# A change to a kernel

A Trainium2 kernel in raw Bass. Each change is traced through the code before it is run; then its result is given, and at the end why.

## The inputs

The reference program's inputs, by name, type and shape:

~~~text
L0_attn_x: float32 [4, 1024, 256]
L0_attn_in_proj_w: float32 [2176, 256]
L0_attn_conv_w: float32 [1024, 1, 4]
L0_attn_conv_b: float32 [1024]
L0_attn_A_param: float32 [16, 64, 64]
L0_attn_ln_w: float32 [1024]
L0_attn_ln_b: float32 [1024]
L0_attn_out_proj_w: float32 [256, 1024]
L0_ffn_router_weight: float32 [16, 256]
L0_ffn_e_bias: float32 [16]
L0_ffn_gate_w: float32 [16, 128, 256]
L0_ffn_up_w: float32 [16, 128, 256]
L0_ffn_down_w: float32 [16, 256, 128]
L0_ffn_sh_gate_w: float32 [256, 256]
L0_ffn_sh_up_w: float32 [256, 256]
L0_ffn_sh_down_w: float32 [256, 256]
~~~

## The kernel

This version passes the check below. Parts that the changes do not touch are left out, as marked.

~~~python
from contextlib import ExitStack
import concourse.bass as bass
from concourse import mybir
P = 128
D = 256
KT = D // P
TOK = 4096
TILE = 512
SUB = TILE // P
NT = TOK // TILE
E = 16
SH = 2
# ... lines 13 to 15 left out
NB = TOK // P
# ... lines 17 to 25 left out
XQ = 4
# ... lines 27 to 40 left out
DI = 1024
CT = DI // P
NST = 64
HALF = P // 2
TAPS = 4
BATCH = 4
PAIRS = DI // 2
# ... lines 48 to 57 left out
def pairs_of_tiles(eng, body):
    for par in range(2):
        body(par, par)
    with eng.Fori(1, NT // 2 - 1) as i:
        for par in range(2):
            body(i * 2 + par, par)
    for par in range(2):
        body(NT - 2 + par, par)
def more(t, ahead):
    return not isinstance(t, int) or t + ahead < NT
# ... lines 68 to 90 left out
def ffn_block(nc, ctx, whole, consts, label, src, dst, scratch, w, shared_sems, nth):
    ident, upper, ones_m = consts["ident"], consts["upper"], consts["ones"]
    def sb(name, shape, dt=F32):
        return ctx.enter_context(nc.sbuf_tensor(f"{label}_{name}", shape, dt))
# ... lines 95 to 107 left out
    wd = sb("wd", [P, NU, D])
    wr = sb("wr", [P, KT, E])
    xn = sb("xn", [P, NB, D])
    xin = sb("xin", [P, NT, SUB, D])
    xq = sb("xq", [P, XQ, SUB, D])
    gbuf = sb("gbuf", [P, GBUF, 4, D])
# ... lines 114 to 123 left out
    bn = sb("bn", [P, SUB, 6])
    mv = sb("mv", [P, NT, SUB, 2])
    var = sb("var", [P, NT, SUB])
    rstd = sb("rstd", [P, NT, SUB])
    nbias = sb("nbias", [P, NT, SUB])
# ... lines 129 to 156 left out
    small_in = sem("small_in")
# ... lines 158 to 160 left out
    x_in = sems("x_in", NT)
    q_in = sems("q_in", XQ)
    var_ready = sem("var_ready")
    rstd_ready = sem("rstd_ready")
    nbias_ready = sem("nbias_ready")
    xn_ready = sem("xn_ready")
    xT_in_psum = sem("xT_in_psum")
# ... lines 168 to 190 left out
    stored = sem("stored")
# ... lines 192 to 231 left out
    def _(sp):
# ... lines 233 to 239 left out
        def load_quad(g, q):
# ... lines 241 to 243 left out
            if load >= XQ:
                old = load - XQ
                og = max(i for i in range(NG) if quad_no(i, 0) <= old)
                sp.wait_ge(xT_in_psum, at_event["routed", (og, 2 * (old - quad_no(og, 0)) + 1)] + 1)
# ... lines 248 to 253 left out
        def store_tile(t):
# ... lines 255 to 257 left out
            sp.dma_start(dst_v[t], xin[:, t]).then_inc(stored, 16)
        sp.dma_start(wr[:], w["router"]).then_inc(small_in, 16)
        sp.dma_start(bias[:], w["e_bias"].partition_broadcast(P)).then_inc(small_in, 16)
        for t in range(NT):
            sp.dma_start(xin[:, t], src_v[t]).then_inc(x_in[t], 16)
# ... lines 263 to 291 left out
        for t in range(TILE0[1], NT):
            if t >= TILE0[2] or combine_at(1, SUB * (t - TILE0[1]) + SUB - 1) + 3 >= RP[2]:
                store_tile(t)
        sp.wait_ge(stored, 16 * NT)
    @block.gpsimd
    def _(pool):
        G = nc.gpsimd
# ... lines 299 to 308 left out
        def rstd_of(t):
            pool.wait_ge(var_ready, t + 1)
            G.tensor_tensor(rstd[:, t], var[:, t], half_neg[:], ALU.pow).then_inc(rstd_ready, 1)
# ... lines 312 to 315 left out
        def scatter(g, b):
            if REST_SCATTER[g] and b and b % REST_SCATTER[g] == 0:
                rest()
            for k in range(4):
                G.indirect_dma_start(xg[g], bass.IndirectOffsetOnAxis(ap=rows[g][:, b, k:k + 1], axis=0),
                                     xn[:, SUB * TILE0[g] + b, :], None, bounds_check=2 * RP[g] * P - 1,
# ... lines 322 to 357 left out
    def _(act):
        A = nc.scalar
        def normalize(t):
            act.wait_ge(x_in[t], 16)
            act.wait_ge(nbias_ready, t + 1)
            for s in range(SUB):
                A.activation(xn[:, t * SUB + s, :], xin[:, t, s, :], ACT.Identity, bias=nbias[:, t, s:s + 1],
                             scale=rstd[:, t, s:s + 1]).then_inc(xn_ready, 1)
        def take_xT(k):
            act.wait_ge(xT_in_psum, k + 1)
# ... lines 368 to 409 left out
    def _(dve):
        V = nc.vector
# ... lines 412 to 419 left out
        def statistics(t):
            new_chain()
            dve.wait_ge(x_in[t], 16)
            for s in range(SUB):
                link(V.bn_stats(bn[:, s, :], xin[:, t, s, :]))
            for s in range(SUB):
                link(V.bn_aggr(mv[:, t, s, :], bn[:, s, :]))
            V.tensor_scalar(var[:, t], mv[:, t, :, 1], LN_EPS, None, ALU.add).then_inc(var_ready, 1)
        def shift_of(t):
            dve.wait_ge(rstd_ready, t + 1)
# ... lines 430 to 437 left out
        def route_group_sums(g):
# ... lines 439 to 442 left out
            link(V.tensor_tensor(by_block(sc_of, g, E), by_block(score_of[g % 2], g, E),
                                 bias[:].unsqueeze(1).broadcast_to([P, GB[g], E]), ALU.add))
# ... lines 445 to 450 left out
            link(V.tensor_tensor(gsum, top1, mid1, ALU.add))
        def route_group_ranks(g):
# ... lines 453 to 455 left out
            link(V.tensor_copy(grank, later[:].unsqueeze(1).broadcast_to([P, GB[g], GROUPS])))
            for d in range(1, GROUPS):
                m = GROUPS - d
                link(V.tensor_tensor(beats[:, :, 0:m], gsum[:, :, 0:m], gsum[:, :, d:], ALU.is_ge))
                link(V.tensor_tensor(grank[:, :, d:], grank[:, :, d:], beats[:, :, 0:m], ALU.add))
# ... lines 461 to 463 left out
            link(V.copy_predicated(seek[:, :, 0:E].rearrange("p s (g c) -> p s g c", c=EPG),
                                   gmask.unsqueeze(3).broadcast_to([P, GB[g], GROUPS, EPG]), by_group(sc_of, g)))
# ... lines 466 to 481 left out
        def place_bases(g):
# ... lines 483 to 487 left out
            link(V.tensor_tensor_scan(run.rearrange("p e s -> p (e s)"), seg[g][:].rearrange("p e s -> p (e s)"),
                                      tot.rearrange("p e s -> p (e s)"), 0.0, ALU.mult, ALU.add))
            link(V.tensor_scalar(tiles[:, 0], run[:, :, GB[g] - 1], 1.0 / P, 63.5 / P, ALU.mult, ALU.add))
            link(V.tensor_scalar(tiles[:, 0], tiles[:, 0], ROUND, None, ALU.add))
            link(V.tensor_scalar(tiles[:, 0], tiles[:, 0], -ROUND, None, ALU.add))
            link(V.tensor_tensor_scan(tiles[:, 1], ones_m[:, 0:E], tiles[:, 0], 0.0, ALU.mult, ALU.add))
            link(V.tensor_tensor(tiles[:, 2], tiles[:, 1], tiles[:, 0], ALU.subtract))
            link(V.tensor_scalar(tiles[:, 2], tiles[:, 2], float(P), 1.0, ALU.mult, ALU.add))
            link(V.tensor_tensor(run, run, tot, ALU.subtract))
            link(V.tensor_tensor(run, run, tiles[:, 2].unsqueeze(2).broadcast_to([P, E, GB[g]]), ALU.add))
        def place_rows(g):
# ... lines 499 to 502 left out
            link(V.tensor_tensor(slot, by_block(counts_of, g, E), run, ALU.add))
# ... lines 504 to 507 left out
            link(V.tensor_scalar(s0.rearrange("p (s k) -> p s k", k=4), s8[:, :, 0:4], -1.0, None, ALU.add))
# ... lines 509 to 514 left out
        def name_tiles(g):
# ... lines 516 to 518 left out
            link(V.tensor_tensor(tiles[:, 3], tiles[:, 1], consts["row_no"][:, 0:1].broadcast_to([P, E]), ALU.is_le))
            link(V.tensor_reduce(e_of[:], tiles[:, 3], AX.X, ALU.add))
# ... lines 521 to 524 left out
        def route_weights(g):
# ... lines 526 to 528 left out
            link(V.tensor_reduce(tsum, wt, AX.X, ALU.add))
            link(V.tensor_scalar(tsum, tsum, 1e-20, None, ALU.add))
            link(V.reciprocal(tsum, tsum))
            link(V.tensor_scalar(tsum, tsum, 1.25, None, ALU.mult))
            V.tensor_tensor(wt, wt, tsum.unsqueeze(2).broadcast_to([P, GB[g], E]), ALU.mult).then_inc(weights_ready, 1)
            dve.wait_ge(weights_ready, g + 1)
        def order_weights(g, ks):
            new_chain()
            same, slot, s8 = by_block(tot_of, g, E), by_block(sc_of, g, E), by_block(s8_of, g, 8)
            for k in ks:
                link(V.tensor_tensor(same, slot, s8[:, :, k:k + 1].broadcast_to([P, GB[g], E]), ALU.is_equal))
                link(V.tensor_tensor(same, same, by_block(wt_of, g, E), ALU.mult))
                link(V.tensor_reduce(w4[g][:, :, k], same, AX.X, ALU.add))
# ... lines 542 to 552 left out
        def take_part(r, yy):
# ... lines 554 to 557 left out
            V.scalar_tensor_tensor(out=part, in0=y_ps[:, yy % 2], scalar=0.5, in1=part,
                                   op0=ALU.mult, op1=ALU.add).then_inc(part_out, 1)
        def combine(g, b):
# ... lines 561 to 566 left out
            for k in range(4):
                ins = V.scalar_tensor_tensor(out=xin[:, n // SUB, n % SUB, :], in0=gbuf[:, n % GBUF, k, :],
                                             scalar=w4[g][:, b, k:k + 1], in1=xin[:, n // SUB, n % SUB, :],
                                             op0=ALU.mult, op1=ALU.add)
# ... lines 571 to 595 left out
        dve.wait_ge(small_in, 32)
# ... lines 597 to 666 left out
    def _(pe):
        T = nc.tensor
        def turn_x(k):
            kind, n = EVENTS[k]
            if kind == "routed":
                load = quad_no(n[0], n[1] // 2)
                pe.wait_ge(q_in[load % XQ], 16 * (load // XQ + 1))
                of = [xq[:, load % XQ, 2 * (n[1] % 2) + s, :] for s in range(2)]
            else:
                pe.wait_ge(xn_ready, SUB * (n // 2 + 1))
                of = [xn[:, 2 * n + s, :] for s in range(2)]
# ... lines 678 to 682 left out
            for s in range(2):
                for d in range(KT):
                    c = (2 * d + s) * P
                    last = T.transpose(xT_ps[:, k % 2, c:c + P], of[s][:, d * P:(d + 1) * P], ident[:])
            last.then_inc(xT_in_psum, 1)
# ... lines 688 to 702 left out
        def weight(of, e):
            if isinstance(e, int):
                return of[:, e, :]
            return of[:, bass.ds(e + SH, 1), :].rearrange("p o c -> p (o c)")
# ... lines 707 to 729 left out
        def down(j, yy, experts):
# ... lines 731 to 740 left out
            for s in range(2):
                for i in units:
                    last = T.matmul(y_ps[:, yy % 2, s * D:(s + 1) * D], hT[:, i % 4, s * P:(s + 1) * P],
# ... lines 744 to 757 left out
        pe.wait_ge(small_in, 32)
# ... lines 759 to 797 left out
def attn_block(nc, ctx, whole, consts, label, src, dst, scratch, w, used):
    ident = consts["ident"]
    def sb(name, shape, dt=F32):
        return ctx.enter_context(nc.sbuf_tensor(f"{label}_{name}", shape, dt))
# ... lines 802 to 806 left out
    xu_ps = psum("xu_ps", [P, 2, TILE])
    zy_ps = psum("zy_ps", [P, 2, TILE])
    y_ps = psum("y_ps", [P, 2, TILE])
    xs = sb("xs", [P, 2, CT, TILE])
    win_hi = sb("win_hi", [P, KT, NCOL], F32R)
    win_lo = sb("win_lo", [P, KT, NCOL], F32R)
    wout = sb("wout", [P, CT, 2, D], F32R)
    taps = sb("taps", [P, CT, TAPS])
    vecs = sb("vecs", [P, 3, CT])
    bias_out = sb("bias_out", [P, D])
    rate = sb("rate", [P, 1])
    tab = sb("tab", [P, 4, P])
    chunk_decay = sb("chunk_decay", [P, 1])
    causal = sb("causal", [P, P], I32)
    flag_f = sb("flag_f", [P, 2])
# ... lines 822 to 828 stand in the diff
    rstd = sb("rstd", [P, SUB])
    xT_hi = sb("xT_hi", [P, 2, KT, TILE], F32R)
    xT_lo = sb("xT_lo", [P, 2, KT, TILE], F32R)
    bc = sb("bc", [P, 2, TILE])
    g = sb("g", [P, 3, TILE])
    g1_hi = sb("g1_hi", [P, 2, TILE], F32R)
    g1_lo = sb("g1_lo", [P, 2, TILE], F32R)
    c_twice = sb("c_twice", [P, 2, TILE], F32R)
    g23_hi = sb("g23_hi", [P, 2, TILE], F32R)
    g23_lo = sb("g23_lo", [P, 2, TILE], F32R)
    m_full = sb("m_full", [P, SUB, P])
    m_hi = sb("m_hi", [P, 2, SUB, P], F32R)
    m_lo = sb("m_lo", [P, 2, SUB, P], F32R)
# ... lines 842 to 847 left out
    tap0 = sb("tap0", [P, TILE])
    carry = sb("carry", [P, CT, TAPS - 1])
    X_hi = sb("X_hi", [P, DI], F32R)
    X_lo = sb("X_lo", [P, DI], F32R)
    S = sb("S", [P, DI])
    S_split = sb("S_split", [P, DI], F32R)
    sz = sb("sz", [P, DI])
    yn = sb("yn", [P, DI])
    ybn = sb("ybn", [P, 2, 6])
    ymv = sb("ymv", [P, 2])
    yvar = sb("yvar", [P, 1])
    yrstd = sb("yrstd", [P, 1])
    yneg = sb("yneg", [P, 1])
# ... lines 861 to 874 stand in the diff
        yn_in_psum ynT_hi_ready ynT_lo_ready out_in_psum out_added u_in_psum S_ready S_hi_ready S_lo_ready
        res_in res_biased stored chain pchain flag_sum flag_ready bias_in_psum
        gx_out gbc_out gbc_in gx_in gh_ready pair_done gchain""".split()
    s = {n: sem(n) for n in names}
    def after(eng, name, count):
        if not isinstance(count, int) or count > 0:
            eng.wait_ge(s[name], count)
    def settle(eng):
        eng.wait_ge(s["init_p"], INIT_P)
    src_v = src.rearrange("(s p) d -> p s d", p=P)
    dst_v = dst.rearrange("(s p) d -> p s d", p=P)
    HALF_COL = NCOL // 2
    PIECES = [(HALF_COL, NCOL), (0, HALF_COL)]
    SPLIT = [(0, 3 * P), (3 * P, HALF_COL)]
    stage = xs[:].rearrange("p a c t -> p (a c t)")
    win_raw = [stage[:, n * KT * HALF_COL:(n + 1) * KT * HALF_COL].rearrange("p (k c) -> p k c", k=KT) for n in range(2)]
    wout_raw = stage[:, KT * NCOL:KT * NCOL + CT * D].rearrange("p (c d) -> p c d", c=CT)
    xg = scratch["x_rows"]
    bcg = scratch["bc_rows"]
    INIT_P = 19
    block = ctx.enter_context(nc.Block())
    @block.sync
    def _(sp):
# ... lines 898 to 908 stand in the diff
        sp.dma_start(rate[0:HALF, :], w["A"][0, :].rearrange("(n o) -> n o", o=1)).then_inc(s["rate_in"], 16)
        sp.dma_start(rate[HALF:P, :], w["A"][0, :].rearrange("(n o) -> n o", o=1)).then_inc(s["rate_in"], 16)
        sp.dma_start(win_raw[1], w["in_proj"][:, :, PIECES[1][0]:PIECES[1][1]]).then_inc(s["w_in1"], 16)
        sp.dma_start(taps[:], w["conv_w"]).then_inc(s["small_in"], 16)
        for i, name in enumerate(("conv_b", "ln_w", "ln_b")):
            sp.dma_start(vecs[:, i, :], w[name]).then_inc(s["small_in"], 16)
        sp.dma_start(ga[:], w["A_pairs"]).then_inc(s["ga_in"], 16)
        sp.dma_start(S[:, 0:CT * NST].rearrange("p (j n) -> p j n", n=NST),
                     w["A"].rearrange("(j p) n -> p j n", p=P)).then_inc(s["a_in"], 16)
        sp.dma_start(sz[:, 0:NST], w["A"][0, :].partition_broadcast(P)).then_inc(s["a_in"], 16)
        sp.dma_start(wout_raw, w["out_proj"]).then_inc(s["w_out"], 16)
        for semaphore in used:
            sp.sem_clear(semaphore)
        load_x(1)
        sp.wait_ge(s["flag_ready"], 1)
        general = sp.value_load(flag[0:1, 0:1], min_val=0, max_val=1)
        def tile_of(v, t):
            if isinstance(t, int):
                return v[:, t * SUB:(t + 1) * SUB, :]
            return v[:, bass.ds(sp.snap(t * SUB), SUB), :]
        def keep_bc(t, par):
            settle(sp)
            with sp.If(general == 1):
# ... lines 932 to 947 stand in the diff
            for q in range(SUB):
                if isinstance(t, int):
                    chunks, kept, sent = SUB * t + q + 1, 16 * (t + 1), 16 * (SUB * t + q + 1)
                else:
                    chunks = sp.snap(SUB * t + q + 1)
                    kept, sent = sp.snap(16 * (t + 1)), sp.snap(16 * (SUB * t + q + 1))
                settle(sp)
                with sp.If(general == 1):
                    settle(sp)
                    sp.wait_ge(s["z_ready"], chunks)
                    sp.dma_start(xg.rearrange("(j p) t -> p j t", p=P),
                                 xs[:, par, :, q * P:(q + 1) * P]).then_inc(s["gx_out"], 16)
                    sp.wait_ge(s["gbc_out"], kept)
                    sp.dma_start(gbc, bcg[par][:, :, q * P:(q + 1) * P]).then_inc(s["gbc_in"], 16)
                    with sp.Fori(0, PAIRS) as pair:
                        for c in range(2):
                            if c == 0:
                                sp.wait_ge(s["gx_out"], sent)
                            sp.dma_start(gx[c * HALF:(c + 1) * HALF, :],
                                         xg[bass.ds(pair * 2 + c, 1), :].broadcast_to([HALF, P])).then_inc(s["gx_in"], 16)
                        sp.wait_ge(s["pair_done"], 1)
# ... lines 969 to 980 stand in the diff
    def _(pool):
        links = [0]
        def link(ins):
            links[0] += 1
            ins.then_inc(s["pchain"], 1)
            pool.wait_ge(s["pchain"], links[0])
        def new_chain():
            pool.sem_clear(s["pchain"])
            links[0] = 0
        G = nc.gpsimd
        made = [0]
        def make(ins):
            made[0] += 1
            ins.then_inc(s["init_p"], 1)
            pool.wait_ge(s["init_p"], made[0])
# ... lines 996 to 1010 left out
        make(G.affine_select(out=upper_twice[:].rearrange("p (i n) -> p i n", i=2),
                             in_=upper_twice[:].rearrange("p (i n) -> p i n", i=2), compare_op=ALU.not_equal, fill=1.0,
                             base=-HALF, pattern=[[0, 2], [-1, HALF]], channel_multiplier=1))
# ... lines 1014 to 1016 left out
        make(G.affine_select(out=causal[:], in_=causal[:], compare_op=ALU.is_ge, fill=0, base=0, pattern=[[1, P]],
                             channel_multiplier=-1))
        make(G.affine_select(out=pick[:, 0:1], in_=ones[:, 0:1], compare_op=ALU.is_ge, fill=0.0, base=HALF - 1,
                             pattern=[[0, 1]], channel_multiplier=-1))
        make(G.affine_select(out=pick[:, 1:2], in_=ones[:, 0:1], compare_op=ALU.is_ge, fill=0.0, base=-HALF,
                             pattern=[[0, 1]], channel_multiplier=1))
        def rstd_of(t):
            pool.wait_ge(s["var_ready"], t + 1)
            G.tensor_tensor(rstd[:], var[:], half_neg[:], ALU.pow).then_inc(s["rstd_ready"], 1)
        def scale_bc(t, par, parts=range(4)):
            pool.wait_ge(s["bc_copied"], 2 * (t + 1))
            for i in parts:
                k, n = ((0, P), (1, P), (0, HALF), (1, HALF))[i]
                to = g[0:n, i, :] if i < 3 else c_twice[0:HALF, par, :]
                G.tensor_tensor(to.rearrange("p (q t) -> p q t", q=SUB),
                                bc[0:n, k, :].rearrange("p (q t) -> p q t", q=SUB),
                                tab[0:n, i, :].unsqueeze(1).broadcast_to([n, SUB, P]), ALU.mult).then_inc(s["g_ready"], 1)
# ... lines 1034 to 1039 stand in the diff
            pool.wait_ge(s["raw_ready"], CT * t + j + 1)
            after(pool, "tap0_ready", CT * t + j)
            before = raw[:, j % 2, 0:TAPS - 1]
            end = raw[:, j % 2, TILE:TILE + TAPS - 1]
            if par == 0:
                link(G.tensor_tensor(carry[:, j, :], end, zeros[:], ALU.add))
                link(G.memset(before, 0.0))
            else:
                link(G.tensor_tensor(before, carry[:, j, :], zeros[:], ALU.add))
                link(G.tensor_copy(carry[:, j, :], end))
            if isinstance(t, int) and t == 0 and j % 2:
                pool.sem_inc(s["tap0_ready"], 1)
                return
            link(G.tensor_scalar(tap0[:], raw[:, j % 2, 0:TILE], taps[:, j, 0:1], None, ALU.mult))
            G.tensor_tensor(xs[:, par, j, :], xs[:, par, j, :], tap0[:], ALU.add).then_inc(s["tap0_ready"], 1)
        pool.wait_ge(s["init_a"], 1)
        G.tensor_scalar(rate[:], rate[:], -1.0, -MAX_RATE, ALU.mult, ALU.max).then_inc(s["rate_ready"], 1)
        rstd_of(0)
        a, b = SPLIT[0]
        pool.wait_ge(s["w_hi"], 2)
        G.tensor_tensor(win_lo[:, :, a:b], win_raw[1][:, :, 0:b - a], win_hi[:, :, a:b].bitcast(F32), ALU.subtract).then_inc(s["w_lo"], 1)
        rstd_of(1)
        pool.wait_ge(s["init_a"], 4)
        pool.wait_ge(s["small_in"], 64)
        pool.wait_ge(s["w_lo_v"], 2)
        for j in range(CT):
            first_tap(0, 0, j)
            if 1 <= j <= 4:
                scale_bc(0, 0, (j - 1,))
        rest_of_m(0, 0)
# ... lines 1070 to 1075 stand in the diff
            nx = 1 - par
            for q in range(SUB):
                c = SUB * t + q
                if more(t, 1):
                    first_tap(t + 1, nx, 2 * q + 1)
                with pool.If(general == 0):
                    pool.wait_ge(s["S_hi_ready"], c + 1)
                    G.tensor_tensor(S_split[0:HALF], S[0:HALF], S_split[0:HALF].bitcast(F32), ALU.subtract).then_inc(s["S_lo_ready"], 1)
                new_chain()
                settle(pool)
# ... lines 1086 to 1097 stand in the diff
                    first_tap(t + 1, nx, 2 * q + 2)
                if q == SUB - 1 and more(t, 2):
                    first_tap(t + 2, par, 0)
                if q == 1 and more(t, 2):
                    rstd_of(t + 2)
        pairs_of_tiles(pool, tile)
    @block.scalar
    def _(act):
        A = nc.scalar
        act.wait_ge(s["rate_in"], 32)
        A.activation(rate[:], rate[:], ACT.Exp).then_inc(s["init_a"], 1)
        act.wait_ge(s["rate_ready"], 1)
        act.wait_ge(s["init_p"], INIT_P)
        A.activation(tab[:], expo, ACT.Exp, scale=rate[:, 0:1]).then_inc(s["init_a"], 1)
        act.wait_ge(s["init_a"], 2)
        A.mul(tab[0:HALF, 0, HALF:P], ones[0:HALF, 0:HALF], 0.0).then_inc(s["init_a"], 1)
        A.activation(chunk_decay[:], rate[:], ACT.Exp, scale=float(P)).then_inc(s["init_a"], 1)
        for n, (a, b) in enumerate(PIECES):
            act.wait_ge(s[f"w_in{n}"], 16)
            A.copy(win_hi[:, :, a:b], win_raw[n]).then_inc(s["w_hi"], 1)
        def round_xT(t, par):
            act.wait_ge(s["xT_in_psum"], t + 1)
            A.copy(xT_hi[:, par], mm_ps[:]).then_inc(s["xT_hi_ready"], 1)
        def copy_bc(t, par, i):
            act.wait_ge(s["bc_in_psum"], 2 * t + i + 1)
            after(act, "g_ready", 4 * t)
# ... lines 1124 to 1136 left out
        def copy_xp(t, par, j):
            act.wait_ge(s["xp_in_psum"], CT * t + j + 1)
            after(act, "conv_done", CT * t + j - 1)
            A.copy(raw[:, j % 2, TAPS - 1:], mm_ps[:, j % 2, :])
            A.activation(xs[:, par, j, :], mm_ps[:, j % 2, :], ACT.Identity, bias=vecs[:, 0, j:j + 1],
                         scale=taps[:, j, TAPS - 1:TAPS]).then_inc(s["raw_ready"], 1)
# ... lines 1143 to 1145 left out
        def round_ynT(c):
            act.wait_ge(s["yn_in_psum"], c + 1)
            after(act, "out_in_psum", c)
            A.copy(ynT_hi[:].rearrange("p c t -> p (c t)"), zy_ps[:].rearrange("p b t -> p (b t)")).then_inc(s["ynT_hi_ready"], 1)
        def round_X(c):
            act.wait_ge(s["X_in_psum"], c + 1)
            after(act, "y_in_psum", c)
            A.copy(X_hi[:], xu_ps[:].rearrange("p b t -> p (b t)")).then_inc(s["X_hi_ready"], 1)
        def normalize_y(c):
            act.wait_ge(s["ynb_ready"], c + 1)
            A.activation(yn[:], yn[:], ACT.Identity, bias=ynb[:, 0:1], scale=yrstd[:, 0:1]).then_inc(s["yn_ready"], 1)
        def silu_z(c):
            act.wait_ge(s["z_in_psum"], c + 1)
            after(act, "y_gated", c)
            A.activation(sz[:], zy_ps[:].rearrange("p b t -> p (b t)"), ACT.Silu).then_inc(s["z_ready"], 1)
        round_xT(0, 0)
        act.wait_ge(s["ga_in"], 16)
        A.activation(ga[:], ga[:], ACT.Exp).then_inc(s["init_a"], 1)
        act.wait_ge(s["init_a"], 5)
        A.activation(ga[:], ga[:], ACT.Exp, scale=-1.0).then_inc(s["init_a"], 1)
        act.wait_ge(s["a_in"], 32)
        A.activation(sz[:, NST:2 * NST], sz[:, 0:NST], ACT.Exp).then_inc(s["init_a"], 1)
        for i in range(2):
            copy_bc(0, 0, i)
        act.wait_ge(s["small_in"], 64)
        act.wait_ge(s["w_lo"], 1)
        act.wait_ge(s["w_lo_v"], 2)
        copy_xp(0, 0, 0)
        copy_xp(0, 0, 1)
        for j in range(2, CT):
            if j == 2:
                act.wait_ge(s["bias_in_psum"], 1)
                A.copy(bias_out[:], y_ps[:, 0, 0:D]).then_inc(s["init_a"], 1)
            silu_x(0, 0, j - 2)
            copy_xp(0, 0, j)
            if j == 3:
                act.wait_ge(s["init_v"], 2)
                A.copy(wout[:, :, 0, :], wout_raw).then_inc(s["w_hi"], 1)
# ... lines 1184 to 1192 left out
        act.wait_ge(s["w_lo_v"], 3)
# ... lines 1194 to 1196 left out
        def tile(t, par):
            nx = 1 - par
            for q in range(SUB):
                c = SUB * t + q
                if not (isinstance(c, int) and c == 0):
                    round_ynT(c - 1)
                if more(t, 1):
                    copy_xp(t + 1, nx, 2 * q + 1)
                if q == 3 and more(t, 2):
                    round_xT(t + 2, par)
                with act.If(general == 0):
                    act.wait_ge(s["y_in_psum"], c + 1)
                    act.wait_ge(s["S_ready"], c + 1)
                    A.copy(S_split[:], S[:]).then_inc(s["S_hi_ready"], 1)
                if more(t, 1):
                    silu_x(t + 1, nx, 2 * q)
                    if q == 0:
                        with act.If(general == 1):
                            settle(act)
                            act.wait_ge(s["gbc_out"], 16 * (t + 1))
                            copy_bc(t + 1, nx, 0)
                        with act.Else():
                            settle(act)
                            copy_bc(t + 1, nx, 0)
                        copy_bc(t + 1, nx, 1)
                    if q == 1:
                        round_g(t + 1, nx)
                    if q == 2:
                        round_bo(t + 1, nx)
                if q < SUB - 1:
                    normalize_y(c)
                    if more(t, 1):
                        copy_xp(t + 1, nx, 2 * q + 2)
                        round_X(c + 1)
                        silu_z(c + 1)
                        silu_x(t + 1, nx, 2 * q + 1)
                        if q == 2:
                            round_m(t + 1, nx)
# ... lines 1235 to 1237 left out
                else:
                    if more(t, 1):
                        silu_x(t + 1, nx, 2 * q + 1)
                    if more(t, 2):
                        copy_xp(t + 2, par, 0)
                    normalize_y(c)
                    if more(t, 1):
# ... lines 1245 to 1247 left out
        round_ynT(SUB * NT - 1)
    @block.vector
    def _(dve):
        V = nc.vector
# ... lines 1252 to 1257 left out
            dve.sem_clear(s["chain"])
            links[0] = 0
        def statistics(t):
            new_chain()
            dve.wait_ge(s["x_in"], 16 * (t + 1))
            for i in range(SUB):
                link(V.bn_stats(bn[:, i, :], x_ln[:, i, :]))
            for i in range(SUB):
                link(V.bn_aggr(mv[:, i, :], bn[:, i, :]))
            V.tensor_scalar(var[:], mv[:, :, 1], LN_EPS, None, ALU.add).then_inc(s["var_ready"], 1)
        def normalize(t):
            dve.wait_ge(s["rstd_ready"], t + 1)
            after(dve, "xT_in_psum", t)
# ... lines 1271 to 1278 stand in the diff
        def rest_of_g(t, par):
            dve.wait_ge(s["g_hi_ready"], 4 * (t + 1))
            for i in range(3):
                gh_, gl_, n = ((g1_hi[:, par, :], g1_lo[:, par, :], P), (g23_hi[:, 0, :], g23_lo[:, 0, :], P),
                               (g23_hi[:, 1, :], g23_lo[:, 1, :], HALF))[i]
                V.tensor_tensor(gl_[0:n], g[0:n, i, :], gh_[0:n].bitcast(F32), ALU.subtract).then_inc(s["g_lo_ready"], 1)
        def rest_of_bo(t, par):
            dve.wait_ge(s["bo_hi_ready"], t + 1)
            V.tensor_tensor(bo_lo[:, par].rearrange("p q t -> p (q t)"), mm_ps[:, 0, :],
                            bo_hi[:, par].rearrange("p q t -> p (q t)").bitcast(F32), ALU.subtract).then_inc(s["bo_lo_ready"], 1)
        def mask_m(t, par):
            settle(dve)
            dve.wait_ge(s["m_in_psum"], t + 1)
            after(dve, "m_lo_ready", t)
            V.copy_predicated(m_full[:], causal[:].unsqueeze(1).broadcast_to([P, SUB, P]),
                              mm_ps[:, 1, :].rearrange("p (q t) -> p q t", q=SUB)).then_inc(s["m_masked"], 1)
        def convolve(t, par, j, since=1, to=TAPS - 1):
            new_chain()
            dve.wait_ge(s["tap0_ready"], CT * t + j + 1)
            acc = xs[:, par, j, :]
            if isinstance(t, int) and t == 0 and j % 2:
                since = 0
            for k in range(since, to):
                ins = V.scalar_tensor_tensor(out=acc, in0=raw[:, j % 2, k:k + TILE], scalar=taps[:, j, k:k + 1], in1=acc,
                                             op0=ALU.mult, op1=ALU.add)
                if k < TAPS - 2:
                    link(ins)
                else:
                    ins.then_inc(s["conv_done"], 1)
        def rest_of_ynT(c):
# ... lines 1309 to 1318 stand in the diff
        dve.wait_ge(s["w_hi"], 1)
        V.tensor_tensor(win_lo[:, :, a:b], win_raw[0], win_hi[:, :, a:b].bitcast(F32), ALU.subtract).then_inc(s["w_lo_v"], 1)
        rest_of_xT(0, 0)
        a, b = SPLIT[1]
        dve.wait_ge(s["w_hi"], 2)
        V.tensor_tensor(win_lo[:, :, a:b], win_raw[1][:, :, a:b], win_hi[:, :, a:b].bitcast(F32), ALU.subtract).then_inc(s["w_lo_v"], 1)
        new_chain()
        dve.wait_ge(s["a_in"], 32)
        link(V.tensor_tensor(S[:, 0:CT * NST].rearrange("p (j n) -> p j n", n=NST),
                             S[:, 0:CT * NST].rearrange("p (j n) -> p j n", n=NST),
                             sz[:, 0:NST].unsqueeze(1).broadcast_to([P, CT, NST]), ALU.not_equal))
        link(V.tensor_reduce(flag_f[:, 0:1], S[:, 0:CT * NST], AX.X, ALU.max))
        dve.wait_ge(s["init_a"], 7)
        link(V.tensor_scalar(sz[:, NST:2 * NST], sz[:, NST:2 * NST], MAX_RATE, None, ALU.is_gt))
        link(V.tensor_reduce(flag_f[:, 1:2], sz[:, NST:2 * NST], AX.X, ALU.max))
        V.tensor_tensor(flag_f[:, 0:1], flag_f[:, 0:1], flag_f[:, 1:2], ALU.add).then_inc(s["init_v"], 1)
# ... lines 1335 to 1338 left out
        for j in range(CT):
            if j == 2:
                dve.wait_ge(s["bias_in_psum"], 1)
                V.tensor_tensor(wout_raw, wout_raw, vecs[:, 1, :].unsqueeze(2).broadcast_to([P, CT, D]),
                                ALU.mult).then_inc(s["init_v"], 1)
            if j == 5:
                dve.wait_ge(s["w_hi"], 3)
                V.tensor_tensor(wout[:, :, 1, :], wout_raw, wout[:, :, 0, :].bitcast(F32), ALU.subtract).then_inc(s["w_lo_v"], 1)
# ... lines 1347 to 1354 left out
        def rest_of_X(c):
            dve.wait_ge(s["X_hi_ready"], c + 1)
            V.tensor_tensor(X_lo[:], xu_ps[:].rearrange("p b t -> p (b t)"), X_hi[:].bitcast(F32),
                            ALU.subtract).then_inc(s["X_lo_ready"], 1)
        rest_of_X(0)
        def statistics_y(c):
# ... lines 1361 to 1366 left out
            V.tensor_scalar(yvar[:], ymv[:, 1:2], LN_EPS, None, ALU.add).then_inc(s["yvar_ready"], 1)
        def tile(t, par):
            nx = 1 - par
            for q in range(SUB):
                c = SUB * t + q
                start = isinstance(c, int) and c == 0
# ... lines 1373 to 1375 left out
                with dve.If(general == 1):
# ... lines 1377 to 1384 left out
                    with dve.Fori(0, PAIRS) as pair:
# ... lines 1386 to 1390 left out
                        V.tensor_tensor_scan(gh, ga[:, bass.ds(pair, 1)].broadcast_to([P, P]), gx,
                                             gs[:, bass.ds(pair, 1)], ALU.mult, ALU.add).then_inc(s["gchain"], 1)
# ... lines 1393 to 1399 left out
                with dve.Else():
                    dve.wait_ge(s["u_in_psum"], c + 1)
                    after(dve, "S_lo_ready", c)
                    u = xu_ps[:].rearrange("p b t -> p (b t)")
                    if first:
                        V.tensor_copy(S[:], u).then_inc(s["S_ready"], 1)
                    else:
                        V.scalar_tensor_tensor(out=S[:], in0=S[:], scalar=chunk_decay[:, 0:1], in1=u,
                                               op0=ALU.mult, op1=ALU.add).then_inc(s["S_ready"], 1)
                if more(t, 1):
                    convolve(t + 1, nx, 2 * q)
                dve.wait_ge(s["y_in_psum"], c + 1)
                dve.wait_ge(s["z_ready"], c + 1)
                after(dve, "yn_in_psum", c)
                V.tensor_tensor(yn[:], y_ps[:].rearrange("p b t -> p (b t)"), sz[:], ALU.mult).then_inc(s["y_gated"], 1)
                if q < SUB - 1:
                    if q == 2 and more(t, 1):
                        rest_of_bo(t + 1, nx)
# ... lines 1418 to 1435 stand in the diff
                else:
# ... lines 1437 to 1449 stand in the diff
            nc.tensor.matmul(out, w_hi, x_hi, start=start, stop=False)
            nc.tensor.matmul(out, w_hi, x_lo, start=False, stop=False)
            return nc.tensor.matmul(out, w_lo, x_hi, start=False, stop=stop)
        def transpose_xn(t):
            pe.wait_ge(s["xn_ready"], SUB * (t + 1))
            after(pe, "raw_ready", CT * t)
            for k in range(KT):
                for i in range(SUB):
                    last = nc.tensor.transpose(mm_ps[:, k, i * P:(i + 1) * P], xn[:, i, k * P:(k + 1) * P], ident[:])
            last.then_inc(s["xT_in_psum"], 1)
        def project(out, col, par):
            for k in range(KT):
                last = product(out, win_hi[:, k, col:col + P], win_lo[:, k, col:col + P], xT_hi[:, par, k, :],
                               xT_lo[:, par, k, :], k == 0, k == KT - 1)
            return last
        def project_bc(t, par):
            for i, col in enumerate((COL_BC, COL_CB)):
                if isinstance(t, int) and t == 0:
# ... lines 1468 to 1474 left out
        def decays(t, par):
            pe.wait_ge(s["raw_ready"], CT * t + (CT if isinstance(t, int) and t == 0 else 6))
# ... lines 1477 to 1490 left out
        def transpose_yn(c):
            pe.wait_ge(s["z_ready"], min(c + 2, SUB * NT) if isinstance(c, int) else c + 2)
# ... lines 1493 to 1496 left out
        def project_out(c):
            pe.wait_ge(s["ynT_lo_ready"], c + 1)
            pe.wait_ge(s["S_ready"], min(c + 2, SUB * NT) if isinstance(c, int) else c + 2)
            for j in range(CT):
                for i in range(2):
                    nc.tensor.matmul(xu_ps[:, 0, 0:D], ynT_hi[:, j, :], wout[:, j, i, :], start=(j == 0 and i == 0), stop=False)
                last = nc.tensor.matmul(xu_ps[:, 0, 0:D], ynT_lo[:, j, :], wout[:, j, 0, :], start=False,
                                        stop=(j == CT - 1))
            last.then_inc(s["out_in_psum"], 1)
        def project_z(c, par, q, n):
            if n == 0:
                after(pe, "ynT_lo_ready", c - 1)
# ... lines 1509 to 1515 left out
        def transpose_x(t, c, par, q):
            if q == 0:
                pe.wait_ge(s["xs_ready"], CT * (t + 1))
            if isinstance(c, int) and c < 2:
                after(pe, "S_ready", c)
            for j in tuple(range(SUB, CT)) + tuple(range(SUB)):
                if j == 0 and not (isinstance(c, int) and c < 2):
                    pe.wait_ge(s["out_added"], c - 1)
                last = nc.tensor.transpose(xu_ps[:, j // SUB, (j % SUB) * P:(j % SUB + 1) * P],
# ... lines 1525 to 1528 left out
        pe.wait_ge(s["w_lo_v"], 1)
        project_bc(0, 0)
        pe.wait_ge(s["w_lo_v"], 2)
        pe.wait_ge(s["w_lo"], 1)
        project_x(0, 0, 0, "bc_copied", 1)
        project_x(0, 0, 1, "bc_copied", 2)
        pe.wait_ge(s["init_v"], 1)
        pe.wait_ge(s["init_p"], INIT_P)
        nc.tensor.matmul(zy_ps[:, 0, 0:1], consts["ones"][:], flag_f[:, 0:1], start=True, stop=True).then_inc(s["flag_sum"], 1)
        pe.wait_ge(s["w_out"], 16)
        pe.wait_ge(s["small_in"], 64)
        for j in range(CT):
            last = nc.tensor.matmul(y_ps[:, 0, 0:D], vecs[:, 2, j:j + 1].broadcast_to([P, P]), wout_raw[:, j, :],
# ... lines 1542 to 1555 left out
        pe.wait_ge(s["init_a"], 8)
        pe.wait_ge(s["w_lo_v"], 3)
        general = pe.value_load(flag[0:1, 0:1], min_val=0, max_val=1)
        def tile(t, par):
            nx = 1 - par
            for q in range(SUB):
                c = SUB * t + q
                start = isinstance(c, int) and c == 0
# ... lines 1564 to 1567 left out
                with pe.If(general == 1):
                    nc.tensor.matmul(xu_ps[:, 0, 0:2], ident[:], pick[:], start=True, stop=True).then_inc(s["u_in_psum"], 1)
                with pe.Else():
                    if q == 0:
                        pe.wait_ge(s["bo_lo_ready"], t + 1)
                    for n in range(2):
                        cols = slice(n * TILE, (n + 1) * TILE)
                        last = product(xu_ps[:, n, :], bo_hi[:, par, q, :], bo_lo[:, par, q, :], X_hi[:, cols], X_lo[:, cols],
                                       True, True)
                    last.then_inc(s["u_in_psum"], 1)
                after(pe, "y_gated", c)
                with pe.If(general == 1):
                    with pe.Fori(0, PAIRS) as pair:
# ... lines 1581 to 1585 left out
                with pe.Else():
# ... lines 1587 to 1590 left out
                    for n in range(2):
# ... lines 1592 to 1594 left out
                        if not first:
                            ca = slice(q * P, (q + 1) * P)
                            nc.tensor.matmul(y_ps[:, n, :], c_twice[:, par, ca], S_split[:, cols], start=False, stop=False)
                            last = nc.tensor.matmul(y_ps[:, n, :], g1_lo[HALF:P, par, ca], S_split[HALF:P, cols],
                                                    start=False, stop=True)
                    last.then_inc(s["y_in_psum"], 1)
                if q == 0 and more(t, 1):
                    project_bc(t + 1, nx)
                if q == 2 and more(t, 1):
                    decays(t + 1, nx)
                if q == 3 and more(t, 2):
# ... lines 1606 to 1608 left out
                if more(t, 1):
                    if q == 0:
                        project_x(t + 1, nx, 2, "bc_copied", 2 * (t + 1) + 1)
                    if q == 1:
                        project_x(t + 1, nx, 4, "raw_ready", CT * (t + 1) + 3)
                    if q == 2:
                        project_x(t + 1, nx, 6, "bo_lo_ready", t + 2)
                if q == 3 and more(t, 1):
                    project_z(c + 1, nx, 0, 0)
                if q == 3 and more(t, 2):
# ... lines 1619 to 1623 left out
                elif more(t, 1):
                    project_z(c + 1, nx, 0, 1)
                    transpose_x(t + 1, c + 1, nx, 0)
                if more(t, 1):
                    if q == 0:
                        project_x(t + 1, nx, 3, "bc_copied", 2 * (t + 1) + 2)
                    if q == 1:
                        project_x(t + 1, nx, 5, "raw_ready", CT * (t + 1) + 4)
                    if q == 2:
                        project_x(t + 1, nx, 7, "m_masked", t + 2)
                if q == 3 and more(t, 2):
                    project_x(t + 2, par, 1, "xT_lo_ready", t + 3)
        pairs_of_tiles(pe, tile)
        transpose_yn(SUB * NT - 1)
        project_out(SUB * NT - 1)
def program(nc, x, in_proj, out_proj, conv_w, conv_b, ln_w, ln_b, A, A_pairs, gate_up, down, router, e_bias, out):
    def scratch(name, shape):
        return nc.dram_tensor(name, shape, F32, kind="Internal").ap()
    x1, x2 = scratch("x1", [TOK, D]), scratch("x2", [TOK, D])
    ffn_w = dict(gate_up=gate_up, down=down, router=router, e_bias=e_bias)
    attn_w = dict(in_proj=in_proj, out_proj=out_proj, conv_w=conv_w, conv_b=conv_b, ln_w=ln_w, ln_b=ln_b, A=A,
                  A_pairs=A_pairs)
    with ExitStack() as whole:
# ... lines 1647 to 1669 left out
        rows = dict(xg=[scratch(f"xg{g}", [2 * RP[g] * P, D]) for g in range(2)],
                    yg=[scratch(f"yg{g}", [2 * RP[g] * P, D]) for g in range(NG)])
# ... lines 1672 to 1680 left out
def kernel(**inputs):
# ... lines 1682 to 1691 left out
    halves = (SH, P, D)
    gate = np.concatenate([i[ffn + "sh_gate_w"].reshape(halves), i[ffn + "gate_w"]])
    up = np.concatenate([i[ffn + "sh_up_w"].reshape(halves), i[ffn + "up_w"]])
    down = np.concatenate([i[ffn + "sh_down_w"].reshape(D, SH, P).transpose(1, 0, 2), i[ffn + "down_w"]])
    arrays = dict(
        x=i[attn + "x"].reshape(TOK, D),
        in_proj=w_in.reshape(NCOL, KT, P).transpose(2, 1, 0),
        out_proj=i[attn + "out_proj_w"].reshape(D, CT, P).transpose(2, 1, 0),
# ... lines 1700 to 1703 left out
        A=i[attn + "A_param"].reshape(DI, NST),
        A_pairs=i[attn + "A_param"].reshape(PAIRS, P).T,
        gate_up=np.stack([gate, up], 1).reshape(NU, 2, P, KT, P).transpose(4, 0, 3, 1, 2).reshape(P, NU, 2 * D),
# ... lines 1707 to 1715 left out
    args.append(nc.dram_tensor("out", (TOK, D), F32, kind="ExternalOutput").ap())
# ... lines 1717 to 1719 left out
~~~

## The check

Each version is built for the chip and then run in the instruction-level simulator with its race detector on. The run must end, and the outputs must be finite and agree with the reference within bounds. A version can fail by a data race, a semaphore race, a deadlock, NaN or inf, wrong values, a read of memory that it has not written, or a refusal by the build. The simulator fills memory that was never written with NaN and refuses most reads of bytes that still belong to an earlier tile.

## Change 1, to the kernel above

~~~diff
--- before.py
+++ after.py
@@ -822,7 +822,7 @@
     flag = sb("flag", [P, 1], I32)
     half_neg = sb("half_neg", [P, SUB])
     x_ln = sb("x_ln", [P, SUB, D])
-    xn = sb("xn", [P, SUB, D])
+    xn = x_ln
     bn = sb("bn", [P, SUB, 6])
     mv = sb("mv", [P, SUB, 2])
     var = sb("var", [P, SUB])
@@ -861,14 +861,14 @@
     ynb = sb("ynb", [P, 1])
     ynT_hi = sb("ynT_hi", [P, CT, P], F32R)
     ynT_lo = sb("ynT_lo", [P, CT, P], F32R)
-    x_res = sb("x_res", [P, SUB, D])
+    x_res = sb("x_res", [P, 2, SUB, D])
     ga = sb("ga", [P, PAIRS])
     gx, gb, gc, gh = (S[:, i * P:(i + 1) * P] for i in range(4))
     gbc = S[:, 4 * P:6 * P].rearrange("p (k t) -> p k t", k=2)
     gs = S_split[:, 0:PAIRS].bitcast(F32)
     pick = sb("pick", [P, 2])
     upper_twice = sb("upper_twice", [P, P])
-    names = """rate_ready w_in0 w_in1 small_in rate_in a_in ga_in w_out w_hi w_lo w_lo_v init_p init_v init_a x_in ln_read var_ready rstd_ready
+    names = """rate_ready w_in0 w_in1 small_in rate_in a_in ga_in w_out w_hi w_lo w_lo_v init_p init_v init_a x_in var_ready rstd_ready
         xn_ready xT_in_psum xT_hi_ready xT_lo_ready bc_in_psum bc_copied g_ready g_hi_ready g_lo_ready bo_in_psum
         bo_hi_ready bo_lo_ready m_in_psum m_masked m_hi_ready m_lo_ready xp_in_psum raw_ready tap0_ready conv_done
         xs_ready X_in_psum X_hi_ready X_lo_ready z_in_psum z_ready y_in_psum y_gated yvar_ready ynb_ready yn_ready
@@ -898,11 +898,11 @@
         def load_x(t):
             if isinstance(t, int):
                 if t:
-                    sp.wait_ge(s["ln_read"], t)
+                    sp.wait_ge(s["xT_in_psum"], t)
                 sp.dma_start(x_ln[:], src_v[:, t * SUB:(t + 1) * SUB, :]).then_inc(s["x_in"], 16)
             else:
                 at = sp.snap(t * SUB)
-                sp.wait_ge(s["ln_read"], t)
+                sp.wait_ge(s["xT_in_psum"], t)
                 sp.dma_start(x_ln[:], src_v[:, bass.ds(at, SUB), :]).then_inc(s["x_in"], 16)
         load_x(0)
         sp.dma_start(win_raw[0], w["in_proj"][:, :, PIECES[0][0]:PIECES[0][1]]).then_inc(s["w_in0"], 16)
@@ -932,16 +932,19 @@
                 sp.wait_ge(s["bc_copied"], 2 * (t + 1))
                 sp.dma_start(bcg[par], bc[:]).then_inc(s["gbc_out"], 16)
         keep_bc(0, 0)
-        def store(t):
+        def store(t, par):
             settle(sp)
             to = tile_of(dst_v, t)
             sp.wait_ge(s["out_added"], SUB * (t + 1))
-            sp.dma_start(to, x_res[:]).then_inc(s["stored"], 16)
-        def load_res(t):
+            sp.dma_start(to, x_res[:, par]).then_inc(s["stored"], 16)
+        def load_res(t, par):
             settle(sp)
             of = tile_of(src_v, t)
-            after(sp, "stored", 16 * t)
-            sp.dma_start(x_res[:], of).then_inc(s["res_in"], 16)
+            if isinstance(t, int):
+                after(sp, "res_biased", t)
+            after(sp, "stored", 16 * (t - 1))
+            sp.dma_start(x_res[:, par], of).then_inc(s["res_in"], 16)
+        load_res(0, 0)
         def tile(t, par):
             if more(t, 2):
                 load_x(t + 2)
@@ -969,12 +972,13 @@
                         sp.sem_clear(s["pair_done"])
                 if q == 0:
                     if not (isinstance(t, int) and t == 0):
-                        store(t - 1)
-                    load_res(t)
+                        store(t - 1, 1 - par)
+                    if more(t, 1):
+                        load_res(t + 1, 1 - par)
                 if q == 1 and more(t, 1):
                     keep_bc(t + 1, 1 - par)
         pairs_of_tiles(sp, tile)
-        store(NT - 1)
+        store(NT - 1, 1)
         sp.wait_ge(s["stored"], 16 * NT)
         sp.wait_ge(s["x_in"], 16 * NT)
     @block.gpsimd
@@ -1034,6 +1038,10 @@
         def rest_of_m(t, par):
             pool.wait_ge(s["m_hi_ready"], t + 1)
             G.tensor_tensor(m_lo[:, par], m_full[:], m_hi[:, par].bitcast(F32), ALU.subtract).then_inc(s["m_lo_ready"], 1)
+        def add_bias(t, par):
+            pool.wait_ge(s["res_in"], 16 * (t + 1))
+            G.tensor_tensor(x_res[:, par], x_res[:, par], bias_out[:].unsqueeze(1).broadcast_to([P, SUB, D]),
+                            ALU.add).then_inc(s["res_biased"], 1)
         def first_tap(t, par, j):
             new_chain()
             settle(pool)
@@ -1070,6 +1078,7 @@
         pool.wait_ge(s["w_lo_v"], 3)
         pool.wait_ge(s["init_a"], 8)
         first_tap(1, 1, 0)
+        add_bias(0, 0)
         pool.wait_ge(s["flag_ready"], 1)
         general = pool.value_load(flag[0:1, 0:1], min_val=0, max_val=1)
         def tile(t, par):
@@ -1086,12 +1095,10 @@
                 pool.wait_ge(s["yvar_ready"], c + 1)
                 link(G.tensor_tensor(yrstd[:], yvar[:], half_neg[:, 0:1], ALU.pow))
                 G.tensor_tensor(ynb[:], yneg[:], yrstd[:], ALU.mult).then_inc(s["ynb_ready"], 1)
-                if q == 1:
-                    pool.wait_ge(s["res_in"], 16 * (t + 1))
-                    G.tensor_tensor(x_res[:], x_res[:], bias_out[:].unsqueeze(1).broadcast_to([P, SUB, D]),
-                                    ALU.add).then_inc(s["res_biased"], 1)
                 if q == 0 and more(t, 1):
                     scale_bc(t + 1, nx)
+                if q == 2 and more(t, 1):
+                    add_bias(t + 1, nx)
                 if q == 3 and more(t, 1):
                     rest_of_m(t + 1, nx)
                 if q < SUB - 1 and more(t, 1):
@@ -1271,8 +1278,6 @@
             for i in range(SUB):
                 V.tensor_scalar(xn[:, i, :], x_ln[:, i, :], mv[:, i, 0:1], rstd[:, i:i + 1],
                                 ALU.subtract, ALU.mult).then_inc(s["xn_ready"], 1)
-            dve.wait_ge(s["xn_ready"], SUB * (t + 1))
-            V.memset(bn[:, 0, 0:1], 0.0).then_inc(s["ln_read"], 1)
         def rest_of_xT(t, par):
             dve.wait_ge(s["xT_hi_ready"], t + 1)
             V.tensor_tensor(xT_lo[:, par], mm_ps[:], xT_hi[:, par].bitcast(F32), ALU.subtract).then_inc(s["xT_lo_ready"], 1)
@@ -1309,10 +1314,10 @@
             dve.wait_ge(s["ynT_hi_ready"], c + 1)
             V.tensor_tensor(ynT_lo[:].rearrange("p c t -> p (c t)"), zy_ps[:].rearrange("p b t -> p (b t)"),
                             ynT_hi[:].rearrange("p c t -> p (c t)").bitcast(F32), ALU.subtract).then_inc(s["ynT_lo_ready"], 1)
-        def add_out(t, c, q):
+        def add_out(t, par, c, q):
             dve.wait_ge(s["out_in_psum"], c + 1)
             dve.wait_ge(s["res_biased"], t + 1)
-            V.tensor_tensor(x_res[:, q, :], xu_ps[:, 0, 0:D], x_res[:, q, :], ALU.add).then_inc(s["out_added"], 1)
+            V.tensor_tensor(x_res[:, par, q, :], xu_ps[:, 0, 0:D], x_res[:, par, q, :], ALU.add).then_inc(s["out_added"], 1)
         statistics(0)
         normalize(0)
         a, b = PIECES[0]
@@ -1418,18 +1423,18 @@
                     statistics_y(c)
                     if q == 2 and more(t, 1):
                         mask_m(t + 1, nx)
+                    if q == 1:
+                        add_out(t, par, c - 1, q - 1)
                     if more(t, 1):
                         convolve(t + 1, nx, 2 * q + 1)
                     if q == 0 and not start:
-                        add_out(t - 1, c - 1, SUB - 1)
+                        add_out(t - 1, nx, c - 1, SUB - 1)
                     if q == 2:
-                        add_out(t, c - 1, q - 1)
+                        add_out(t, par, c - 1, q - 1)
                     if q == 0 and more(t, 2):
                         statistics(t + 2)
                     if q == 1 and more(t, 1):
                         rest_of_g(t + 1, nx)
-                    if q == 1:
-                        add_out(t, c - 1, q - 1)
                     if q == 2 and more(t, 2):
                         normalize(t + 2)
                     rest_of_X(c + 1)
@@ -1437,13 +1442,13 @@
                     if more(t, 2):
                         rest_of_xT(t + 2, par)
                     statistics_y(c)
-                    add_out(t, c - 1, q - 1)
+                    add_out(t, par, c - 1, q - 1)
                     if more(t, 1):
                         convolve(t + 1, nx, 2 * q + 1)
                         rest_of_X(c + 1)
         pairs_of_tiles(dve, tile)
         rest_of_ynT(SUB * NT - 1)
-        add_out(NT - 1, SUB * NT - 1, SUB - 1)
+        add_out(NT - 1, 1, SUB * NT - 1, SUB - 1)
     @block.tensor
     def _(pe):
         def product(out, w_hi, w_lo, x_hi, x_lo, start, stop):
~~~

### Trace

1. Hunks in order.
 - `xn = x_ln`: one buffer.
 - `x_res` becomes [P, 2, SUB, D]; the name `ln_read` goes.
 - `load_x` waits on `xT_in_psum`.
 - `store` and `load_res` take `par`, `load_res` gains a `res_biased` wait for integer t, and tile 0's residual is loaded before the loop, tile t+1's in tile t.
 - `store(NT - 1, 1)`.
 - Pool's `add_bias(0, 0)` runs before the loop, `add_bias(t + 1, nx)` at q == 2.
 - `normalize` loses a wait and the marker memset.
 - `add_out` takes `par`, and the q == 1 call moves ahead of `convolve`.

2. Space. `xn` held 4·256·4 = 4096 bytes per partition, and the second `x_res` slot adds 4096. The net is zero, with one semaphore fewer. Operand types and engines are unchanged.

3. Does the alias let a load overwrite rows still in use? The only printed reader of `xn` is `transpose_xn(t)`, which increments `xT_in_psum` once, on its last transpose. The Trainium skill (TensorE) says matmuls complete in program order, so t+1 covers all eight transposes. `load_x(1)` waits for 1, so tile 0 is transposed. In tile 0, `load_x(2)` waits for 2. In tile 5, `load_x(7)` waits for 7, after tile 6's transposes. Readers of raw `x_ln` are the statistics and `normalize`. The transposes waited for `xn_ready` at 4(t+1), and `normalize` waited for `rstd_ready`, which follows the linked statistics. All readers precede the load.

4. Is the in-place `tensor_scalar` sound? Input and output are the same `[:, i, :]`, with identical addresses. The Vector page warns about partial overlap shifted by some elements. Here the shift is zero, and each port reads an element before writing that element. `mv` and `rstd` are separate buffers. This closes.

5. What went with the removed `dve.wait_ge(s["xn_ready"], ...)`? It separated `normalize(t)` from later Vector writes to `mv`. `statistics(t+1)` first waits `x_in` at 16(t+2), whose load waited `xT_in_psum` at t+1, hence `xn_ready` at 4(t+1). The reads of `mv` and `rstd` are finished by then. The memset only dirtied `bn`, which `bn_stats` rewrites.

6. Can the later wait form a cycle? `load_x(1)` needs transposes of tile 0, which need `statistics(0)`, Pool's `rstd_of(0)`, `normalize(0)` and constants; every DMA of the preamble before `load_x(1)` is already issued. In tile t, SP needs transposes of t+1. `round_xT(t + 2, par)` at Scalar's q == 3 indicates they are taken in tile t-1, q == 3; PE lines 1606 to 1608 are left out. Their data come from `normalize(t+1)`, Vector tile t-1 q == 2, which needs the load issued at the head of tile t-1. `statistics(t + 2)` in tile t follows later. No edge returns to SP's new wait.

7. Residual slots. In tile t, SP does `store(t - 1, 1 - par)` and then `load_res(t + 1, 1 - par)`. With argument u = t+1, the wait is `stored` at 16(u-1) = 16t, so stores 0 to t-1 have landed.
 - t = 0: u = 1, wait 0 is skipped, and slot 1 is unused.
 - t = 1: u = 2, wait 16, slot 0 freed by store 0.
 - t = 4: u = 5, wait 64, slot 1 freed by store 3.
 - t = 6: u = 7, wait 96, store 5 landed.
 - t = 7: no load.
 The closing `store(7)` uses slot 1, and 7 is odd. `store(6)` and `store(7)` may overlap in flight, but they touch different slots and DRAM rows, and the only remaining wait is the full 128, which needs both.

8. Can Pool's `res_in` wait be met by mixed increments of two loads? The Trainium skill (DMA) warns that two DMAs in flight on one semaphore fill each other's counts. For u = 1 the wait `res_biased` at 1 comes after Pool passed `res_in` at 16. For u = 2 it is 2. Inside the `Fori` that wait is absent. Take u = 3, issued in tile 2 after `stored` reaches 32. Store 1 waited `out_added` at 8, so chunk 7 was added; its path runs through `yn_ready`, `normalize_y(7)` and `ynb_ready` at 8. Pool issues that increment in tile 1 q == 3, after `add_bias(2, 0)` at q == 2 waited `res_in` at 48. So load 2 was complete before load 3 starts. For u = 6 the same holds through chunk 19. The absent wait is supplied by this chain.

9. Residual reads. `add_bias(0, 0)` reads `bias_out`, written by Scalar's eighth `init_a` increment (rate, tab, mul, chunk decay, ga twice, sz, bias); Pool waits `init_a` at 8 just before. `add_out(t, ...)` waits `res_biased` at t+1. In tile t q == 0, `add_out(t - 1, nx, ...)` uses slot 1-par and precedes `store(t-1)` through `out_added` at 4t, then load t+1, then `add_bias(t+1)`. Each `par` matches its tile; the tail uses 1.

10. Does the residual order deadlock? `add_bias(t+1)` at Pool q == 2 needs SP's q == 0 load, which needs `out_added` 4t from Vector's q == 0. Chunk 4t-1 requires Pool only up to `first_tap(t + 1, nx, 1)` at the head of tile t's q == 0, ahead of q == 2. For the start, `load_res(0, 0)` follows `keep_bc(0, 0)`, needing at most `bc_copied` at 2; Pool's `add_bias(0)` comes before its tile loop. `load_res(1)` waits for it while `load_x(1)` is already issued. No cycle.

11. Does `add_out` at q == 1, now before `convolve(t + 1, nx, 3)`, block? It needs `out_in_psum` at c, from `project_out(c-1)`, which asks for `ynT_lo_ready` c and `S_ready` c+1. The `S_ready` write is printed earlier in the Vector body. The position of `rest_of_ynT(c-1)` and of PE's `project_out` is left out. Neighbouring PE work at q == 1 is `project_x` 4, needing raw count +3, and 5, needing +4. Scalar's `copy_xp` 3 for that waits `conv_done` +2, reached by `convolve` 1 at q == 0. `silu_x` 2 needs `convolve` 2, issued before `add_out`. Pool's `first_tap` 3 needs raw +4, besides Pool's own earlier increments. Nothing printed asks for `convolve` 3 first, and q == 3 already uses this order. `rest_of_g` moves later on Vector, and its result serves the next tile's decays, called at PE q == 2.

12. PSUM at the moved read. `add_out` reads `xu_ps` bank 0. `transpose_x(c+1)` fills bank 1 first and waits `out_added` at c before j == 0. Bank 0 remains protected.

13. Weighing. The riskiest new access is the DMA into the shared `x_ln`, closed by `sp.wait_ge(s["xT_in_psum"], t)`. Next is the unpaired `res_in` wait in the loop, closed through `ynb_ready`. The residual doubt is the left-out PE order. The forecast is a pass.

Verdict before the run: it passes the check (chance of passing: 87 in 100).

### Result

The version passed the check.

## Why change 1 passed

A near version was refused by the build:

~~~text
AssertionError: ran out of SBUF while allocating tensor at_x_res (dt.float32[128, 2, 4, 256]); need 8192B, have 8000B (base=221344, top=229344)
  line 1722, in kernel: program(nc, *args)
  line 1681, in program: attn_block(nc, ctx, whole, consts, "at", x1, x2,
  line 864, in attn_block: x_res = sb("x_res", [P, 2, SUB, D])
  line 801, in sb: return ctx.enter_context(nc.sbuf_tensor(f"{label}_{name}", shape, dt))
~~~

From that version to this one (the hunks that bear on the fault; 3 others are left out):

~~~diff
--- before.py
+++ after.py
@@ -823,5 +823,5 @@
     half_neg = sb("half_neg", [P, SUB])
     x_ln = sb("x_ln", [P, SUB, D])
-    xn = sb("xn", [P, SUB, D])
+    xn = x_ln
     bn = sb("bn", [P, SUB, 6])
     mv = sb("mv", [P, SUB, 2])
@@ -863,5 +863,5 @@
     ynT_lo = sb("ynT_lo", [P, CT, P], F32R)
     x_res = sb("x_res", [P, 2, SUB, D])
-    ga = S_split[:, PAIRS:2 * PAIRS].bitcast(F32)
+    ga = sb("ga", [P, PAIRS])
     gx, gb, gc, gh = (S[:, i * P:(i + 1) * P] for i in range(4))
     gbc = S[:, 4 * P:6 * P].rearrange("p (k t) -> p k t", k=2)
@@ -899,9 +899,9 @@
             if isinstance(t, int):
                 if t:
-                    sp.wait_ge(s["ln_read"], t)
+                    sp.wait_ge(s["xT_in_psum"], t)
                 sp.dma_start(x_ln[:], src_v[:, t * SUB:(t + 1) * SUB, :]).then_inc(s["x_in"], 16)
             else:
                 at = sp.snap(t * SUB)
-                sp.wait_ge(s["ln_read"], t)
+                sp.wait_ge(s["xT_in_psum"], t)
                 sp.dma_start(x_ln[:], src_v[:, bass.ds(at, SUB), :]).then_inc(s["x_in"], 16)
         load_x(0)
@@ -941,4 +941,6 @@
             settle(sp)
             of = tile_of(src_v, t)
+            if isinstance(t, int):
+                after(sp, "res_biased", t)
             after(sp, "stored", 16 * (t - 1))
             sp.dma_start(x_res[:, par], of).then_inc(s["res_in"], 16)
@@ -1277,6 +1279,4 @@
                 V.tensor_scalar(xn[:, i, :], x_ln[:, i, :], mv[:, i, 0:1], rstd[:, i:i + 1],
                                 ALU.subtract, ALU.mult).then_inc(s["xn_ready"], 1)
-            dve.wait_ge(s["xn_ready"], SUB * (t + 1))
-            V.memset(bn[:, 0, 0:1], 0.0).then_inc(s["ln_read"], 1)
         def rest_of_xT(t, par):
             dve.wait_ge(s["xT_hi_ready"], t + 1)
~~~

The tightest place is space. The change grows `x_res` to `sb("x_res", [P, 2, SUB, D])`: 2·4·256·4 = 8192 bytes per partition, 4096 more than before. In the near version `xn` was still `sb("xn", [P, SUB, D])`, and the build stopped at `x_res`: "need 8192B, have 8000B", 192 bytes short. Its `ga`, laid inside `S_split`, could not help enough: that saves 2048 bytes, but `ga` is allocated after `x_res`.

`xn = x_ln` removes 4096 bytes ahead of that point. It leaves 12096, and 3904 after `x_res`; `ga` as its own tensor takes 2048 of those. The rule, a capacity limit, comes from the message.

The alias is sound only with longer protection of `x_ln`. The rows are now needed until they are transposed, and `sp.wait_ge(s["xT_in_psum"], t)` holds the next load until then. `last.then_inc(s["xT_in_psum"], 1)` sits on the eighth transpose, and the TensorEngine page says matmuls complete in program order. The old `ln_read` marker followed only the normalization, so it would release the rows too early; that variant was not run.

The second slot is kept by `after(sp, "stored", 16 * (t - 1))`, and two loads on `res_in` are kept apart at t = 1 by `after(sp, "res_biased", t)`, later by the chain through `ynb_ready`. The near version did not have the `res_biased` wait and stopped at the allocation, so its refusal says nothing about either wait.

The trace in hindsight. The forecast was right. Step 2 decided the point that broke the near version: 4096 bytes removed against 4096 added. Steps 3 and 5 closed the alias, and steps 7 and 8 the two residual slots; their counts (7, 96, 48, chunks 7 and 19) recount correctly. Step 6 rested partly on PE lines left out, inferring the transposes from `round_xT(t + 2, par)`. Step 11 rested on the unseen places of `rest_of_ynT` and `project_out`. The pass settles both doubts about deadlock in the simulator for the tested input; it shows nothing about the chip.

To carry over. When a change doubles one on-chip buffer and pays for it by aliasing two others, add the bytes at the grown buffer's own allocation. Then check that the reload of the shared buffer waits for the last reader of the aliased data, not for its writer.
